# A change to a kernel

A Trainium2 kernel in Tile for eight cores. Each change is traced through the code before it is run; then its result is given, and at the end why.

## The inputs

From the reference program:

~~~python
kernel_name = 'mk_early_fusion_d1_tok_img256_r4_0d6dc0'
~~~

The reference program's inputs, by name, type and shape, before any split over the cores:

~~~text
x: bfloat16 [2, 64, 128, 64]
txt: bfloat16 [2, 128, 64]
L0_tok_W: bfloat16 [64, 1152]
L0_attn_W_qkv: bfloat16 [64, 192]
L0_attn_b_qkv: bfloat16 [192]
L0_attn_W_out: bfloat16 [64, 64]
L0_attn_b_out: bfloat16 [64]
L0_ffn_ln1_w: bfloat16 [64]
L0_ffn_ln2_w: bfloat16 [64]
L0_ffn_wq: bfloat16 [64, 64]
L0_ffn_wk: bfloat16 [32, 64]
L0_ffn_wv: bfloat16 [32, 64]
L0_ffn_wo: bfloat16 [64, 64]
L0_ffn_router_w: bfloat16 [8, 64]
L0_ffn_w1: bfloat16 [8, 170, 64]
L0_ffn_w2: bfloat16 [8, 64, 170]
L0_ffn_w3: bfloat16 [8, 170, 64]
~~~

## The kernel

This version passes the check below. Parts that the changes do not touch are left out, as marked.

~~~python
import numpy as np
import ml_dtypes
from concourse import mybir
import concourse.bass as bass
BF = mybir.dt.bfloat16
F32 = mybir.dt.float32
FR = mybir.dt.float32r
H16 = mybir.dt.float16
I32 = mybir.dt.int32
ET = mybir.EngineType
ALU = mybir.AluOpType
ACTF = mybir.ActivationFunctionType
AX = mybir.AxisListType
GROUPS = [list(range(8))]
NE, HID = 8, 170
ROUNDS = [[0, 2], [1, 3, 7], [4, 5, 6, 8]]
def input_shard_spec():
    return {}
def _width(kb):
    return 144 - 16 * kb
def _tables():
    bf = ml_dtypes.bfloat16
# ... lines 23 to 58 left out
    for i in range(8):
# ... lines 60 to 73 left out
        for k in range(128):
# ... lines 75 to 80 left out
            pc[i, k, 116] = 16 * (k // 2) + 2 * i + k % 2
    return t0, t1, t2, kpos, pc, 1 / fac
SAFE2 = 80.0 ** 2
PAIRS = [(0, 2), (4, 6), (1, 3), (5, 7)]
def kernel(tc, ins, outs):
    nc = tc.nc
    V, S, T, G, SY = nc.vector, nc.scalar, nc.tensor, nc.gpsimd, nc.sync
# ... lines 88 to 98 left out
    MAN = {ET.PE, ET.Activation, ET.DVE}
    redo, redo2 = tc.alloc_semaphore("redo"), tc.alloc_semaphore("redo2")
    with tc.sbuf_pool(name="sb", bufs=1) as sb:
        def tile(name, shape, dt=BF):
            return sb.tile(shape, dt, name=name)
# ... lines 104 to 107 left out
        SHIFT = tile("SHIFT", [128, 1], F32)
        EP38 = tile("EP38", [128, 1], F32)
        FZ = tile("FZ", [128, 512])
# ... lines 111 to 114 left out
        GS = tile("GS", [8, 512])
        MK = tile("MK", [128, 9, 128], F32)
        PC = tile("PC", [128, 120], F32)
        X = tile("X", [128, 2, 16, 64])
        XL = tile("XL", [128, 2, 64])
        TX = tile("TX", [32, 64])
        Wqkv = tile("Wqkv", [64, 192])
        Wout = tile("Wout", [64, 64])
        BQ = tile("BQ", [128, 192])
        BV = tile("BV", [64, 1])
        BO = tile("BO", [64, 1])
        LN = tile("LN", [128, 2])
        WQ3 = tile("WQ3", [128, 64])
        WO = tile("WO", [64, 64])
        RW = tile("RW", [8, 64])
        WA = tile("WA", [128, 8, 2, 64])
        WB = tile("WB", [64, 8, 2, 64])
        W2 = tile("W2", [64, 8, 192])
        WS = tile("WS", [128, 2, 64])
        HT = tile("HT", [128, 3, 128], F32)
        QC = tile("QC", [64, 2, 32])
        YNC = tile("YNC", [64, 2, 2, 128], H16)
        RK = tile("RK", [128, 3, 2, 4, 16], H16)
        RQ = tile("RQ", [128, 3, 2, 2, 4, 16], H16)
        VA = tile("VA", [128, 2, 9, 96], FR)
        ONE = tile("ONE", [128, 1])
        WOP = tile("WOP", [64, 2, 2, 32])
        OUT = tile("OUT", [128, 128])
        OUTC = tile("OUTC", [16, 128])
        PL1 = tile("PL1", [64, 2, 66])
        IDR = tile("IDR", [128, 128], FR)
        IDH = tile("IDH", [128, 128], H16)
        IDF = tile("IDF", [128, 128], F32)
        IDD = tile("IDD", [128, 64], F32)
        ZS = tile("ZS", [64, 64], FR)
        KQ = tile("KQ", [128, 2], F32)
        RHS1 = tile("RHS1", [128, 320], F32)
        RHS2 = tile("RHS2", [64, 192], F32)
        CVO = tile("CVO", [64, 1], F32)
        BQF = tile("BQF", [128, 192], F32)
        WO2 = tile("WO2", [64, 2, 64])
        RWT = tile("RWT", [64, 8], F32)
# ... lines 157 to 159 left out
        with tc.manual_schedule(engines=MAN | {ET.SP}):
# ... lines 161 to 167 left out
            W = ins["L0_tok_W"]
# ... lines 169 to 209 left out
            for nm, s in (("L0_ffn_w1", 0), ("L0_ffn_w3", 1)):
                w = ins[nm].rearrange("(j k) h c -> h j k c", k=2)
                for k in range(2):
                    sl = s if k == 0 else 1 - s
                    SY.dma_start(out=WA[:, k::2, sl, :], in_=w[0:128, :, k, :])
                    SY.dma_start(out=WB[0:42, k::2, sl, :], in_=w[128:170, :, k, :])
            G.tensor_copy(IDR[:], ident)
            G.tensor_copy(IDD[0:64, :], TB1[0:64, 0:64])
            G.tensor_copy(IDD[64:128, :], TB1[64:128, 64:128])
            G.tensor_copy(IDF[:], ident)
            G.tensor_copy(IDH[:], ident)
            G.memset(ONE[:], 1.0)
# ... lines 222 to 230 left out
            G.tensor_copy(WOP[:, :, :, 0:16], WO[:].rearrange("p (g a d) -> p a g d", a=2, g=2))
            G.tensor_copy(ZS[:], TB1[0:64, 256:320])
            pp_cm = tc.psum_pool(name="p1", bufs=1)
            pp = pp_cm.__enter__()
            def pa(shape, dt=F32, tag="a", bufs=2):
                return pp.tile(shape, dt, tag=tag, bufs=bufs, name=tag)
            wtile = [pp.tile([128, 512], F32, tag="warm", bufs=1, name="warm")]
            def warm(*cols):
                for n in cols:
                    T.matmul(wtile[0][:, 0:n], lhsT=FZ[:, 0:128], rhs=FZ[:, 0:n], start=True, stop=True, skip_group_check=True)
            warm(*[512] * 6)
            WP = pa([128, 8, 64])
            WSP = pa([128, 64])
# ... lines 244 to 249 left out
            T.matmul(WSP[64:128, 63:64], lhsT=Wl[:], rhs=Cs[0:18, 0:1], start=True, stop=True)
            warm(512, 512, 256)
            WE = tile("WE", [128, 8, 2, 64])
            S.activation(WE[:, :, 0, :], WP[:], ACTF.Copy, scale=unscale)
            V.scalar_tensor_tensor(WE[:, 0:4, 1, :], in0=WP[:, 0:4], scalar=unscale, in1=WE[:, 0:4, 0, :], op0=ALU.mult, op1=ALU.subtract)
            V.scalar_tensor_tensor(WE[:, 4:8, 1, :], in0=WP[:, 4:8], scalar=unscale, in1=WE[:, 4:8, 0, :], op0=ALU.mult, op1=ALU.subtract)
# ... lines 256 to 258 left out
            HP = [pa([128, 128]), pa([128, 128])]
            def tokens(n, p0, p1):
                for p in range(p0, p1):
                    T.matmul(HP[n][:], lhsT=WE[:, p].rearrange("q a o -> q (a o)"), rhs=X[:, :, 8 * n + p, :], start=p == 0, stop=n == 0 and p == 7)
# ... lines 263 to 275 left out
            tokens(1, 0, 8)
            T.matmul(HP[1][:], lhsT=WS[:].rearrange("q a o -> q (a o)"), rhs=XL[:], start=False, stop=True)
            S.copy(RHS1[:, 128:192], w_ps[:, 128:192])
            TXP = pa([64, 32], BF, tag="w", bufs=2)
# ... lines 280 to 284 left out
            T.matmul(w_psp[:], lhsT=Pd, rhs=Pm, start=True, stop=True)
            warm(512, 512)
            V.tensor_copy(RHS1[:, 192:256], w_ps3[:])
            V.tensor_scalar(RHS1[:, 256:320], w_psp[:], 0.125, None, op0=ALU.mult)
# ... lines 289 to 301 left out
            WQT = tile("WQT", [64, 128], F32)
            lnq = tile("lnq", [64, 1], F32)
            G.tensor_scalar(lnq[:], lnf[0:64, 0:1], 0.25, None, op0=ALU.mult)
            PS1 = [pp.tile([128, 320], F32, tag="tri", bufs=3, name="PS1") for t in range(3)]
# ... lines 306 to 312 left out
            S.activation(sqj[:], PS1[1][:, 256:320], ACTF.Square, accum_out=var[:, 1:2])
            S.activation(r1[:], var[:], ACTF.Ln, bias=EP5[:])
            S.activation(r1[:], r1[:], ACTF.Exp, scale=-0.5)
            w_ps4 = pa([64, 1], tag="w", bufs=2)
            T.matmul(w_ps4[:], lhsT=Wout[:], rhs=BV[:], start=True, stop=True)
            V.tensor_tensor(CVO[:], w_ps4[:], BO[:], op=ALU.add)
            def expert_pe(e2):
                wp = pa([128, 2, 192], BF, tag="w", bufs=2)
                for k in range(2):
                    e = 2 * e2 + k
                    T.transpose(wp[:, k, 0:128], WA[:, e].rearrange("p a c -> p (a c)"), ident)
                    T.transpose(wp[:, k, 128:192], WB[:, e].rearrange("p a c -> p (a c)"), id64)
                return wp
            def expert_copy(e2, wp):
                S.activation(W13[:, 2 * e2:2 * e2 + 2, :], wp[:], ACTF.Copy, scale=lnf[:, 1:2])
            warm(*[512] * 8)
            QKV = tile("QKV", [128, 3, 192], H16)
            S2t = tile("S2t", [128, 3, 2, 64])
# ... lines 331 to 333 left out
            BB = tile("BB", [128, 3, 64], F32)
            for t in range(3):
                S.activation(BB[:, t, :], PS1[t][:, 192:256], ACTF.Copy, scale=r1[:, t:t + 1])
            S.activation(WQT[:, 0:64].rearrange("p (a g d) -> p a g d", a=2, g=2), wt_ps[:, 0:64].rearrange("p (g a d) -> p a g d", a=2, g=2),
                         ACTF.Copy, scale=lnq[:])
            S.activation(WQT[:, 64:128], wt_ps[:, 64:128], ACTF.Copy, scale=lnf[0:64, 0:1])
            for t in range(3):
                V.scalar_tensor_tensor(S2t[:, t, 1, :], in0=QKV[:, t, 64:128], scalar=1.0, in1=QKV[:, t, 64:128], op0=ALU.mult, op1=ALU.mult, accum_out=sums[:, t, 1:2])
# ... lines 342 to 354 left out
            KV = [KVa, KVb]
            for t in range(2):
                for b in range(2):
                    sl = slice(64 * b, 64 * b + 64)
                    T.matmul(KV[b][:, 0:64], lhsT=QKV[sl, t, 128:192], rhs=K2[sl, t, :], start=t == 0, stop=False, skip_group_check=True)
            for b in range(2):
                T.matmul(KV[b][:, 0:64], lhsT=QKV[0:32, 2, 128:192], rhs=K2[0:32, 2 + b, :], start=False, stop=False, skip_group_check=True)
            for t in range(2):
                for b in range(2):
                    sl = slice(64 * b, 64 * b + 64)
                    T.matmul(KV[b][:, 64:65], lhsT=K2s[sl, t, :], rhs=ONE[sl], start=False, stop=False, skip_group_check=True)
            for b in range(2):
                T.matmul(KV[b][:, 64:65], lhsT=K2s[0:32, 2 + b, :], rhs=ONE[0:32], start=False, stop=True, skip_group_check=True)
            V.tensor_copy(PL1[:, 0, 0:65], KVa[:, 0:65])
            S.copy(PL1[:, 1, 0:65], KVb[:, 0:65])
# ... lines 370 to 378 left out
            for t in range(3):
                m = 128 if t < 2 else 32
                T.matmul(h1[t], lhsT=IDD[:], rhs=HT[:, t, 0:m], start=t < 2, stop=False, skip_group_check=True)
                T.matmul(h1[t], lhsT=BB[:, t, :], rhs=IDF[:, 0:m], start=False, stop=False, skip_group_check=True)
            for t in range(3):
                V.scalar_tensor_tensor(S2t[:, t, 0, :], in0=QKV[:, t, 0:64], scalar=1.0, in1=QKV[:, t, 0:64], op0=ALU.mult, op1=ALU.mult, accum_out=sums[:, t, 0:1])
# ... lines 385 to 388 left out
            V.tensor_scalar(den[:], sums[:, :, 0], 1e-7, 1e-12, op0=ALU.add, op1=ALU.mult)
            wp0 = expert_pe(0)
            S.activation(q4s[:], q4s[:], ACTF.Ln, bias=EP38[:])
            S.activation(q4s[:], q4s[:], ACTF.Exp, scale=0.5)
            S.copy(RHS2[:, 0:128], w_ps5[:])
            G.tensor_copy(RHS2[:, 128:192], RHS1[0:64, 256:320])
            expert_copy(0, wp0)
            V.tensor_tensor(den[:], q4s[:], den[:], op=ALU.max)
            V.reciprocal(den[:], den[:])
            Q2 = tile("Q2", [128, 3, 64])
            V.tensor_tensor(Q2[:], S2t[:, :, 0, :], den[:].unsqueeze(2).to_broadcast([128, 3, 64]), op=ALU.mult)
            QTP = pa([64, 3, 128], BF, tag="w")
# ... lines 401 to 407 left out
            for b in range(2):
                for r in range(8):
                    T.matmul(M2P[:, b, :], lhsT=EV1[:, r, 66 * b:66 * b + 64], rhs=Wout[:], start=r == 0, stop=r == 7)
            wp1 = expert_pe(1)
            ss = tile("ss", [64, 2], F32)
            EV1v = EV1[:].rearrange("p r (b f) -> p b r f", b=2)
            V.tensor_reduce(ss[:], EV1v[:, :, :, 64], axis=AX.X, op=ALU.add)
            V.tensor_scalar(ss[:], ss[:], 1e-24, 1152.0, op0=ALU.max, op1=ALU.mult)
            S.activation(ss[:], ss[:], ACTF.Ln)
            S.activation(ss[:], ss[:], ACTF.Exp, scale=-0.5)
            M2 = tile("M2", [64, 2, 64])
            V.tensor_tensor(M2[:], M2P[:], ss[:].unsqueeze(2).to_broadcast([64, 2, 64]), op=ALU.mult)
            for b in range(2):
                m2 = M2[:, b, :]
                for t in range(2):
                    T.matmul(h1[t][:, 64 * b:64 * b + 64], lhsT=m2, rhs=Q2T[:, t, 64 * b:64 * b + 64], start=False, stop=b == 1 and t == 1, skip_group_check=True)
                T.matmul(h1[2], lhsT=m2, rhs=QC[:, b, :], start=False, stop=b == 1, skip_group_check=True)
            H1T = tile("H1T", [64, 3, 128], F32)
            G.memset(H1T[:, 2, 32:128], 0.0)
            V.tensor_scalar(H1T[:, 0, :], H1P[0][:, 0:128], CVO[:, 0:1], None, op0=ALU.add)
            S.activation(H1T[:, 1, :], H1P[1][:], ACTF.Identity, bias=CVO[:, 0:1])
            V.tensor_scalar(H1T[:, 2, 0:32], H1P[0][:, 128:160], CVO[:, 0:1], None, op0=ALU.add)
            expert_copy(1, wp1)
            expert_copy(2, expert_pe(2))
            PS2 = [pp.tile([128, 192], F32, tag="tri", bufs=3, name="PS2") for t in range(3)]
            for t in range(3):
                T.matmul(PS2[t][:], lhsT=H1T[:, t, :], rhs=RHS2[:], start=True, stop=True)
            warm(*[512] * 5)
            var2 = tile("var2", [128, 3], F32)
            r2 = tile("r2", [128, 3], F32)
            sc = tile("sc", [128, 3], F32)
            for t in range(3):
                S.activation(sqj[:], PS2[t][:, 128:192], ACTF.Square, accum_out=var2[:, t:t + 1])
            S.activation(sc[:], var2[:], ACTF.Ln, bias=EP11[:], scale=1.000001)
            S.activation(sc[:], sc[:], ACTF.Exp, scale=-0.5)
            S.activation(r2[:], var2[:], ACTF.Ln, bias=EP5[:])
            S.activation(r2[:], r2[:], ACTF.Exp, scale=-0.5, bias=LN8[:])
            gx = tile("gx", [128, 3, 64], F32)
            rot = tile("rot", [128, 3, 6, 2, 2, 8], F32)
# ... lines 447 to 465 left out
            for t in range(3):
                S.activation(gx[:, t, :], PS2[t][:, 128:192], ACTF.Copy, scale=r2[:, t:t + 1])
            for b in range(1):
                wo_ps = pa([64, 2, 64], BF, tag="w", bufs=2)
# ... lines 470 to 473 left out
            T.transpose(rw_ps[:], RW[:], ident[0:8, 0:8])
            S.activation(RWT[:], rw_ps[:], ACTF.Copy, scale=lnf[0:64, 1:2])
            KTP = [pa([128, 160], H16), pa([128, 128], H16)]
            RKf = RK[:].rearrange("p t g u d -> p t (g u d)")
# ... lines 478 to 480 left out
            PL2 = tile("PL2", [128, 2, 144], H16)
            def by_query(dst, n):
                return dst[:, :, 0:128].rearrange("p b (v n) -> p n b v", n=2)[:, n]
            def by_batch(src):
                return src.rearrange("p (b v) -> p b v", b=2)
            V.tensor_copy(by_query(PL2, 0), by_batch(KTP[0][:, 0:128]))
            S.copy(by_query(PL2, 1), by_batch(KTP[1][:]))
            V.tensor_copy(PL2[:, :, 128:144], by_batch(KTP[0][:, 128:160]))
            EV2 = tile("EV2", [128, 8, 288], H16)
            with tc.collective(replica_groups=GROUPS, shared_outs=[EV2[:]], sems=1) as cc:
                (s2,) = cc.sems
                n = cc.remote_dma_broadcast_einops(EV2[:], PL2[:].rearrange("p a f -> p (a f)"), remote_sem=s2, repeat="R p f -> S p R f")
                cc.wait_inc(s2, n, acquire=[EV2[:]])
            kq2 = tile("kq2", [128, 18, 16], F32)
            n2 = tile("n2", [128, 18], F32)
            G.tensor_tensor(kq2[:, 0:6, :], kf[:].rearrange("p t g d -> p (t g) d"), kf[:].rearrange("p t g d -> p (t g) d"), op=ALU.mult)
            RQv = RQ[:].rearrange("p t a g u d -> p t (a g) u d")
            V.tensor_copy(RQv[:, :, :, 0, :], qf[:])
            S.copy(RQv[:, :, :, 1, :], qf[:])
            V.tensor_tensor(RQv[:, :, :, 2, :], qf[:], RQv[:, :, :, 0, :], op=ALU.subtract)
            V.tensor_reduce(n2[:, 0:6], kq2[:, 0:6, :], axis=AX.X, op=ALU.add)
            G.tensor_tensor(kq2[:, 6:18, :], qf[:].rearrange("p t h d -> p (t h) d"), qf[:].rearrange("p t h d -> p (t h) d"), op=ALU.mult)
            V.tensor_reduce(KQ[:, 0:1], n2[:, 0:6], axis=AX.X, op=ALU.max)
            QT = tile("QT", [128, 2, 2, 144], H16)
            warm(512, 512)
            RQf = RQ[:].rearrange("p t a g u d -> p t a (g u d)")
            QP = [pa([128, 320], H16), pa([128, 256], H16)]
            for a in range(2):
                T.transpose(QP[0][:, 128 * a:128 * a + 128], RQf[:, 0, a, :], IDH[:])
                T.transpose(QP[1][:, 128 * a:128 * a + 128], RQf[:, 1, a, :], IDH[:])
                T.transpose(QP[0][:, 256 + 32 * a:288 + 32 * a], RQf[0:32, 2, a, :], IDH[0:32, 0:32])
            for a in range(2):
                V.tensor_copy(by_query(QT[:, :, a, :], 0), by_batch(QP[0][:, 128 * a:128 * a + 128]))
                S.copy(by_query(QT[:, :, a, :], 1), by_batch(QP[1][:, 128 * a:128 * a + 128]))
                V.tensor_copy(QT[:, :, a, 128:144], by_batch(QP[0][:, 256 + 32 * a:288 + 32 * a]))
            w2q = pa([128, 4, 64], BF, tag="w", bufs=2)
            for j, (ea, eb) in enumerate(PAIRS):
                T.transpose(w2q[0:64, j, :], W2[:, ea, 128:192], id64)
                T.transpose(w2q[64:128, j, :], W2[:, eb, 128:192], id64)
            V.tensor_copy(W2B[:], w2q[:])
            w2p = pa([128, 8, 64], BF, tag="w", bufs=2)
            for e in range(8):
                T.transpose(w2p[:, e, :], W2[:, e, 0:128], id64)
            S.copy(W2A[:], w2p[:])
            expert_copy(3, expert_pe(3))
            warm(512, 512)
            EVK = tile("EVK", [128, 8], F32)
            with tc.collective(replica_groups=GROUPS, shared_outs=[EVK[:]], sems=1) as cc:
                (s4,) = cc.sems
                n = cc.remote_dma_broadcast_einops(EVK[:].unsqueeze(2), KQ[:, 0:1], remote_sem=s4, repeat="R p f -> S p R f")
                cc.wait_inc(s4, n, acquire=[EVK[:]])
            pp_cm.__exit__(None, None, None)
            pp_cm = tc.psum_pool(name="p2", bufs=1)
            pp = pp_cm.__enter__()
            G.memset(VA[:, 0].bitcast(F32), 0.0)
            G.memset(VA[:, 1].bitcast(F32), 0.0)
            G.memset(VA[:, :, :, 16:17].bitcast(F32), 1.0)
            G.memset(VA[:, :, :, 80:81].bitcast(F32), 1.0)
            G.memset(YNC[:], 0.0)
            G.dma_start(out=MK[:].rearrange("p k f -> p (k f)"), in_=kp_d[:, :].to_broadcast([128, 1152]))
            KT = tile("KT", [128, 2, 9, 128], H16)
            def kt_copy(eng, b, k0, k1):
                (eng.copy if eng is S else eng.tensor_copy)(
                    KT[:, b, k0:k1, :].rearrange("p k (r u) -> p k r u", u=16),
                    EV2[:, :, 144 * b + 16 * k0:144 * b + 16 * k1].rearrange("p r (k u) -> p k r u", u=16))
# ... lines 546 to 550 left out
            wtile[0] = pp.tile([128, 512], F32, tag="warm", bufs=1, name="warm")
            YP = [pp.tile([64, 2, 144], F32, name="YP%d" % b) for b in range(2)]
            SP_, PT, OFF = {}, {}, {}
            def scores(b, rd):
                sp = pp.tile([128, 2, 512], F32, name="sp", tag="sp", bufs=2)
                off, offs = 0, []
                for kb in ROUNDS[rd]:
                    w = _width(kb)
                    for g in range(2):
                        T.matmul(sp[:, g, off:off + 2 * w], lhsT=KT[64 * g:64 * g + 64, b, kb, :],
                                 rhs=QT[64 * g:64 * g + 64, b, :, 16 * kb:144], start=True, stop=True)
                    offs.append(off)
                    off += 2 * w
                SP_[b, rd], OFF[b, rd] = sp, (offs, off)
            def probs(b, rd):
                offs, used = OFF[b, rd]
                pt = sb.tile([128, 2, 512], FR, name="pt", tag="pt", bufs=3)
                S.activation(pt[:, :, 0:used], SP_[b, rd][:, :, 0:used], ACTF.Exp, bias=SHIFT[:])
                for kb, o in zip(ROUNDS[rd], offs):
                    blk = pt[:, :, o:o + 2 * _width(kb)].rearrange("p g (a q) -> p g a q", a=2)[:, :, :, 0:16]
                    V.tensor_tensor(blk, blk, PC[:, 98:114].unsqueeze(1).unsqueeze(1).to_broadcast([128, 2, 2, 16]), op=ALU.mult)
                PT[b, rd] = pt
            def values(b):
                vp = pp.tile([128, 9, 32], F32, name="vp", tag="m", bufs=1)
                for kb in range(9):
                    T.matmul(vp[:, kb, :], lhsT=KT[:, b, kb, :], rhs=TB1[:, 320:352], start=True, stop=True)
                V.tensor_copy(VA[:, b].rearrange("p k (g c) -> p k g c", c=16)[:, :, 0::4, :], vp[:].rearrange("p k (g c) -> p k g c", g=2))
            def outputs(b, rd):
                for kb, o in zip(ROUNDS[rd], OFF[b, rd][0]):
                    w = _width(kb)
                    for g in (1, 0):
                        T.matmul(YP[b][0:64 if g else 32, :, 16 * kb:144], lhsT=VA[:, b, kb, 32 * g:32 + 64 * g], rhs=PT[b, rd][:, g, o:o + 2 * w],
                                 start=(kb, g) == (0, 1), stop=(kb, g) == (8, 0), skip_group_check=True)
            YN = tile("YN", [64, 2, 2, 144], H16)
            YS = tile("YS", [64, 2, 2, 144], FR)
            ZR = tile("ZR", [64, 2, 2, 144], F32)
            def normalise(b):
                zpt = pp.tile([64, 2, 144], F32, name="zp", tag="m", bufs=1)
                zp = [zpt[:, 0, :], wtile[0][0:64, 0:144]]
                for a in range(2):
                    V.tensor_copy(YS[:, b, a, :], YP[b][:, a, :])
                    T.matmul(zp[a], lhsT=ZS[:], rhs=YS[:, b, a, :], start=True, stop=True)
                    S.activation(ZR[:, b, a, :], zp[a], ACTF.Ln)
                for a in range(2):
                    S.activation(ZR[:, b, a, :], ZR[:, b, a, :], ACTF.Exp, scale=-1.0)
                    V.tensor_tensor(YN[:, b, a, :], YS[:, b, a, :], ZR[:, b, a, :], op=ALU.mult)
            KQ2 = tile("KQ2", [128, 2], F32)
            kqm = tile("kqm", [1, 2], F32)
            safe = tile("safe", [1, 1], I32)
            order = [(b, rd) for b in range(2) for rd in range(3)]
            scores(*order[0])
            scores(*order[1])
            values(0)
            for k in range(6):
                probs(*order[k])
                if k + 2 < 6:
                    scores(*order[k + 2])
                if k == 1:
                    V.tensor_reduce(n2[:, 6:18], kq2[:, 6:18, :], axis=AX.X, op=ALU.add)
                    V.tensor_reduce(KQ2[:, 1:2], n2[:, 6:18], axis=AX.X, op=ALU.max)
                    V.tensor_reduce(KQ2[:, 0:1], EVK[:], axis=AX.X, op=ALU.max)
                if k == 1:
                    values(1)
                if k == 3:
                    V.tensor_reduce(kqm[:], kqt[:], axis=AX.X, op=ALU.max)
                    V.tensor_tensor(kqm[:, 0:1], kqm[:, 0:1], kqm[:, 1:2], op=ALU.mult)
                    V.tensor_scalar(safe[:], kqm[:, 0:1], SAFE2, None, op0=ALU.is_le)
                if k == 5:
                    is_safe = nc.values_load(safe[:], min_val=0, max_val=1)
                outputs(*order[k])
                if k == 5:
                    normalise(0)
                if k == 2:
                    kqt = pp.tile([1, 2, 128], F32, name="kqt", tag="m", bufs=1)
                    for u in range(2):
                        T.matmul(kqt[:, u, :], lhsT=KQ2[:, u:u + 1], rhs=IDF[:], start=True, stop=True)
            s8 = pp.tile([128, 2, 512], F32, name="s8", tag="sp", bufs=2)
            s8v = s8[:].rearrange("p a (k f) -> p (a k) f", f=128)
            s1_ = pp.tile([128, 288], F32, name="s1_", tag="m", bufs=1)
            MKC = tile("MKC", [16, 9, 128], F32)
            junk = tile("junk", [128, 8, 128], F32)
            RM = [tile("RM0", [128, 2, 4, 2], F32), tile("RMC", [16, 2, 4, 2], F32)]
            NM = [tile("NM0", [128, 2, 4], F32), tile("NMC", [16, 2, 4], F32)]
            NMT = tile("NMT", [4, 2, 144], F32)
            NB = tile("NB", [128, 2, 2, 2, 144], F32)
            ptr = tile("ptr", [128, 2, 512], FR)
            count = [0]
            def do(eng, method, *args, wait=True, **kw):
                if count[0] and wait:
                    eng.wait_ge(redo, count[0])
                getattr(eng, method)(*args, **kw).then_inc(redo, 1)
                count[0] += 1
            count2 = [0]
            def do2(eng, method, *args, wait=True, **kw):
                if count2[0] and wait:
                    eng.wait_ge(redo2, count2[0])
                getattr(eng, method)(*args, **kw).then_inc(redo2, 1)
                count2[0] += 1
            with tc.If(is_safe < 1):
                with tc.tile_critical(name="rowmax"):
# ... lines 651 to 653 left out
                    for b in range(2):
                        for g in range(2):
                            sl = slice(64 * g, 64 * g + 64)
                            for a in range(2):
                                for u, (q0, m, mk) in enumerate(((0, 128, MK), (128, 16, MKC))):
                                    for h in range(2):
                                        do(T, "matmul", s8[0:m, h, :], lhsT=QT[sl, b, a, q0:q0 + m], rhs=KT[sl, b, 4 * h:4 * h + 4, :], start=True, stop=True, wait=h == 0)
                                    do(T, "matmul", s1_[0:m, 0:128], lhsT=QT[sl, b, a, q0:q0 + m], rhs=KT[sl, b, 8, :], start=True, stop=True, wait=False)
                                    do(V, "tensor_tensor_reduce", junk[0:m], s8v[0:m], mk[0:m, 0:8, :], 1.0, -3.0e38, ALU.add, ALU.max, RM[u][:, a, 2 * b + g, 0:1])
                                    do(V, "tensor_tensor_reduce", junk[0:m, 0, :], s1_[0:m, 0:128], mk[0:m, 8, :], 1.0, -3.0e38, ALU.add, ALU.max, RM[u][:, a, 2 * b + g, 1:2])
                    s1v = s1_[0:4, :].rearrange("p (a q) -> p a q", a=2)
                    for u, (q0, m) in enumerate(((0, 128), (128, 16))):
                        do(V, "tensor_reduce", NM[u][:], RM[u][:], axis=AX.X, op=ALU.max, negate=True)
                        for a in range(2):
                            do(T, "matmul", s1v[:, a, q0:q0 + m], lhsT=NM[u][:, a, :], rhs=IDF[0:m, 0:m], start=True, stop=True)
                    do(V, "tensor_copy", NMT[:], s1v)
                    for b in range(2):
                        for g in range(2):
                            do(T, "matmul", s8[:, g, 0:288], lhsT=IDF[0:4, 2 * b + g:2 * b + g + 1].to_broadcast([4, 128]), rhs=NMT[:], start=True, stop=True)
                        do(V, "tensor_copy", NB[:, b].rearrange("p g a q -> p g (a q)"), s8[:, :, 0:288])
            with tc.If(is_safe < 1):
                with tc.tile_critical(name="redo"):
                    for b, rd in order:
                        offs, used = OFF[b, rd]
                        for k, (kb, o) in enumerate(zip(ROUNDS[rd], offs)):
                            w = _width(kb)
                            for g in range(2):
                                do2(T, "matmul", s8[:, g, o:o + 2 * w], lhsT=KT[64 * g:64 * g + 64, b, kb, :],
                                    rhs=QT[64 * g:64 * g + 64, b, :, 16 * kb:144], start=True, stop=True, wait=k == 0 and g == 0)
                        for kb, o in zip(ROUNDS[rd], offs):
                            sv = s8[:, :, o:o + 2 * _width(kb)].rearrange("p g (a q) -> p g a q", a=2)
                            do2(V, "tensor_tensor", sv, sv, NB[:, b, :, :, 16 * kb:144], op=ALU.add)
                        do2(V, "tensor_scalar", s8[:, :, 0:used], s8[:, :, 0:used], 0.0, None, op0=ALU.min)
                        do2(S, "activation", ptr[:, :, 0:used], s8[:, :, 0:used], ACTF.Exp)
                        for kb, o in zip(ROUNDS[rd], offs):
                            blk = ptr[:, :, o:o + 2 * _width(kb)].rearrange("p g (a q) -> p g a q", a=2)[:, :, :, 0:16]
                            do2(V, "tensor_tensor", blk, blk, PC[:, 98:114].unsqueeze(1).unsqueeze(1).to_broadcast([128, 2, 2, 16]), op=ALU.mult)
                        for k, (kb, o) in enumerate(zip(ROUNDS[rd], offs)):
                            w = _width(kb)
                            for g in (1, 0):
                                do2(T, "matmul", YP[b][0:64 if g else 32, :, 16 * kb:144], lhsT=VA[:, b, kb, 32 * g:32 + 64 * g], rhs=ptr[:, g, o:o + 2 * w],
                                    start=(kb, g) == (0, 1), stop=(kb, g) == (8, 0), skip_group_check=True, wait=k == 0 and g == 1)
                    s2v = s1_[0:64, :].rearrange("p (a q) -> p a q", a=2)
                    do2(V, "tensor_copy", YS[:, 0], YP[0][:])
                    do2(T, "matmul", s2v, lhsT=ZS[:], rhs=YS[:, 0], start=True, stop=True)
                    do2(S, "activation", ZR[:, 0], s2v, ACTF.Ln)
                    do2(S, "activation", ZR[:, 0], ZR[:, 0], ACTF.Exp, scale=-1.0)
                    do2(V, "tensor_tensor", YN[:, 0], YS[:, 0], ZR[:, 0], op=ALU.mult)
            normalise(1)
            for b in range(2):
                V.tensor_copy(YNC[:, b, :, 16 * b:16 * b + 16], YN[:, b, :, 128:144])
            op_ = pp.tile([128, 3, 64], F32, name="op_", tag="m", bufs=1)
            for n in range(2):
                for b in range(2):
                    for a in range(2):
                        T.matmul(op_[64 * b:64 * b + 64, n, :], lhsT=YN[:, b, a, n:128:2], rhs=WO2[:, a, :], start=a == 0, stop=a == 1, skip_group_check=True)
            for b in range(2):
                for a in range(2):
                    T.matmul(op_[:, 2, :], lhsT=YNC[:, b, a, :], rhs=WO2[:, a, :], start=(a, b) == (0, 0), stop=(a, b) == (1, 1), skip_group_check=True)
            xr = tile("xr", [128, 3, 64], F32)
            V.tensor_tensor(xr[:], op_[:], gx[:], op=ALU.add)
            pp_cm.__exit__(None, None, None)
            pp_cm = tc.psum_pool(name="p3", bufs=1)
            pp = pp_cm.__enter__()
            xrc = tile("xrc", [32, 64], FR)
            G.tensor_copy(xrc[:], xr[0:32, 2, :])
            wtile[0] = pp.tile([128, 2, 512], F32, name="hp", tag="hp", bufs=2)[:, 0, :]
            warm(512)
            sq = tile("sq", [128, 3, 64], F32)
            var3 = tile("var3", [128, 3], F32)
            for t in range(3):
                V.scalar_tensor_tensor(sq[:, t, :], in0=xr[:, t, :], scalar=1.0, in1=xr[:, t, :], op0=ALU.mult, op1=ALU.mult, accum_out=var3[:, t:t + 1])
            S.activation(var3[:], var3[:], ACTF.Ln, bias=EP6[:], scale=1.0 / 64)
            S.activation(var3[:], var3[:], ACTF.Exp, scale=-0.5)
            S.preload_act_table_set("silu_and_others")
            warm(512)
            fl = tile("fl", [128, 3, 64], F32)
            V.tensor_tensor(fl[:], xr[:], var3[:].unsqueeze(2).to_broadcast([128, 3, 64]), op=ALU.mult)
            acc = pp.tile([128, 4, 64], F32, name="acc")
            for t in range(2):
                T.matmul(acc[:, t, :], lhsT=H1T[0:64, t, :], rhs=IDF[0:64, 0:64], start=t == 0, stop=False, skip_group_check=True)
            for u in range(2):
                T.matmul(acc[0:16, 2 + u, :], lhsT=H1T[0:64, 2, u:32:2], rhs=IDF[0:64, 0:64], start=False, stop=False, skip_group_check=True)
            ftp = [pp.tile([64, 160], F32, name="ftp0", tag="a", bufs=3), pp.tile([64, 128], F32, name="ftp1", tag="a", bufs=3)]
            T.transpose(ftp[0][:, 0:128], fl[:, 0, :], IDF[:])
            T.transpose(ftp[0][:, 128:160], fl[0:32, 2, :], IDF[0:32, 0:32])
            T.transpose(ftp[1][:], fl[:, 1, :], IDF[:])
            for u in range(2):
                T.matmul(acc[0:16, 2 + u, :], lhsT=IDR[0:32, u:32:2], rhs=xrc[:], start=False, stop=False, skip_group_check=True)
            FT2 = tile("FT2", [128, 288])
            FTR = tile("FTR", [64, 3, 128], F32)
            G.memset(FTR[:, 2, :], 0.0)
            V.tensor_copy(FTR[:, 0, :], ftp[0][:, 0:128])
            V.tensor_copy(FTR[:, 2, 0:32], ftp[0][:, 128:160])
            S.copy(FT2[0:64, 128:256], ftp[1][:])
            S.copy(FT2[64:128, 128:256], ftp[1][:])
            V.tensor_copy(FTR[:, 1, :], ftp[1][:])
            for h in range(2):
                sl = slice(64 * h, 64 * h + 64)
                S.copy(FT2[sl, 0:128], ftp[0][:, 0:128])
                S.copy(FT2[sl, 256:288], ftp[0][:, 128:160])
            LP = pp.tile([128, 3, 8], F32, name="LP", tag="a", bufs=3)
            for t in (0, 2, 1):
                T.matmul(LP[:, t, :], lhsT=FTR[:, t, :], rhs=RWT[:], start=True, stop=True)
            mx = tile("mx", [128, 3, 8], F32)
            for t in range(3):
                V.max(mx[:, t, :], LP[:, t, :])
            E = tile("E", [128, 3, 8], F32)
            EM = tile("EM", [128, 3, 8], F32)
            sa = tile("sa", [128, 3], F32)
            se = tile("se", [128, 3], F32)
            V.tensor_tensor(E[:], LP[:], mx[:, :, 0:1].to_broadcast([128, 3, 8]), op=ALU.subtract)
            S.activation(E[:], E[:], ACTF.Tanh, scale=0.5)
            V.tensor_scalar(EM[:], E[:], -1.0, 1.0, op0=ALU.mult, op1=ALU.add)
            V.reciprocal(EM[:], EM[:])
            V.scalar_tensor_tensor(E[:], in0=E[:], scalar=1.0, in1=EM[:], op0=ALU.add, op1=ALU.mult)
            for t in range(3):
                V.scalar_tensor_tensor(EM[:, t, :], in0=LP[:, t, :], scalar=mx[:, t, 1:2], in1=E[:, t, :], op0=ALU.is_ge, op1=ALU.mult, accum_out=sa[:, t:t + 1])
            V.tensor_reduce(se[:], E[:], axis=AX.X, op=ALU.add)
            V.scalar_tensor_tensor(sa[:], in0=se[:], scalar=1e-9, in1=sa[:], op0=ALU.mult, op1=ALU.add)
            V.reciprocal(sa[:], sa[:])
            wg = tile("wg", [128, 3, 8])
            V.tensor_tensor(wg[:], EM[:], sa[:].unsqueeze(2).to_broadcast([128, 3, 8]), op=ALU.mult)
            chunks = [("A", e) for e in range(8)] + [("B", 0), ("B", 2), ("B", 1), ("B", 3)]
            GF = tile("GF", [128, 4, 288])
            WGT = tile("WGT", [8, 288])
            def parts_of(c):
                kind, idx = chunks[c]
                return [(idx, 0, 128)] if kind == "A" else [(PAIRS[idx][0], 0, 64), (PAIRS[idx][1], 64, 64)]
            SIL, HPS = {}, {}
            def up(c):
                hp = pp.tile([128, 2, 512], F32, name="hp", tag="hp", bufs=2)
                for u in range(2):
                    lo = 0 if chunks[c + u][0] == "A" else 128
                    for e, q0, m in parts_of(c + u):
                        bb = 0 if e % 2 == 0 else 64
                        T.matmul(hp[q0:q0 + m, u, 0:288], lhsT=W13[bb:bb + 64, e, lo:lo + m], rhs=FT2[bb:bb + 64, :], start=True, stop=True)
                sil = sb.tile([128, 2, 288], BF, name="sil", tag="sil", bufs=3)
                S.activation(sil[:], hp[:, :, 0:288], ACTF.Silu)
                SIL[c], SIL[c + 1] = sil[:, 0, :], sil[:, 1, :]
            def gate(j):
                gp = pp.tile([128, 288], F32, name="gp", tag="a", bufs=3)
                T.matmul(gp[:], lhsT=GS[:, 128 * j:128 * j + 128], rhs=WGT[:], start=True, stop=True)
                V.tensor_tensor(GF[:, j, :], FT2[:], gp[:], op=ALU.mult)
            H3, HH = {}, {}
            def lin(c):
                h3s = [pp.tile([128, 288], F32, name="h3", tag="a", bufs=3) for u in range(2)]
                jobs = [[], []]
                for u in range(2):
                    lo = 0 if chunks[c + u][0] == "A" else 128
                    for e, q0, m in parts_of(c + u):
                        bb = 64 if e % 2 == 0 else 0
                        jobs[u].append((h3s[u][q0:q0 + m, :], W13[bb:bb + 64, e, lo:lo + m], GF[bb:bb + 64, e // 2, :]))
                for pair in zip(*jobs):
                    for o, w, r in pair:
                        T.matmul(o, lhsT=w, rhs=r, start=True, stop=True)
                for u in range(2):
                    hh = sb.tile([128, 288], BF, name="hh", tag="hh", bufs=4)
                    V.tensor_tensor(hh[:], SIL[c + u], h3s[u][:], op=ALU.mult)
                    HH[c + u] = hh
            def down(c):
                kind, idx = chunks[c]
                w2 = W2A[:, idx, :] if kind == "A" else W2B[:, idx, :]
                hh = HH[c]
                for t in range(2):
                    T.matmul(acc[:, t, :], lhsT=hh[:, 128 * t:128 * t + 128], rhs=w2, start=False, stop=c == 11, skip_group_check=True)
                for u in range(2):
                    T.matmul(acc[0:16, 2 + u, :], lhsT=hh[:, 256 + u:288:2], rhs=w2, start=False, stop=c == 11, skip_group_check=True)
            up(0)
            up(2)
            wtile[0] = pp.tile([128, 512], F32, name="wt", tag="a", bufs=3)
            warm(*[512] * 3)
            wgp = pp.tile([8, 288], BF, name="wgp", tag="a", bufs=3)
            for t in range(2):
                T.transpose(wgp[:, 128 * t:128 * t + 128], wg[:, t, :], ident)
            T.transpose(wgp[:, 256:288], wg[0:32, 2, :], ident[0:32, 0:32])
            V.tensor_copy(WGT[:], wgp[:])
            gate(0)
            gate(1)
            lin(0)
            for c in range(2, 12, 2):
                if c in (2, 4):
                    gate(c // 2 + 1)
                if c + 2 < 12:
                    up(c + 2)
                lin(c)
                down(c - 2)
                down(c - 1)
            down(10)
            down(11)
            V.tensor_tensor(OUT[:], acc[:, 0:2, :].rearrange("p n c -> p (n c)"), xr[:, 0:2, :].rearrange("p n c -> p (n c)"), op=ALU.add)
            S.copy(OUTC[:], acc[0:16, 2:4, :].rearrange("p n c -> p (n c)"))
            pp_cm.__exit__(None, None, None)
            EV3 = tile("EV3", [128, 8, 128])
            EVC = tile("EVC", [16, 8, 128])
            with tc.collective(replica_groups=GROUPS, shared_outs=[EV3[:], EVC[:]], sems=1) as cc:
                (s3,) = cc.sems
# ... lines 851 to 859 left out
~~~

## The check

Each version is built for the chip and then run in the instruction-level simulator with its race detector on. The run must end, and the outputs must be finite and agree with the reference within bounds. A version can fail by a data race, a semaphore race, a deadlock, NaN or inf, wrong values, a read of memory that it has not written, or a refusal by the build. The simulator fills memory that was never written with NaN and refuses most reads of bytes that still belong to an earlier tile. Tile gives a tile its slot at its first write; tiles of one tag take their slots in the order in which the code first writes them, while other ready work may be reordered; a deadlock over slots is found when the kernel is built.

## Change 1, to the kernel above

~~~diff
--- before.py
+++ after.py
@@ -502,7 +502,8 @@
             G.tensor_tensor(kq2[:, 6:18, :], qf[:].rearrange("p t h d -> p (t h) d"), qf[:].rearrange("p t h d -> p (t h) d"), op=ALU.mult)
             V.tensor_reduce(KQ[:, 0:1], n2[:, 0:6], axis=AX.X, op=ALU.max)
             QT = tile("QT", [128, 2, 2, 144], H16)
-            warm(512, 512)
+            expert_copy(3, expert_pe(3))
+            warm(512)
             RQf = RQ[:].rearrange("p t a g u d -> p t a (g u d)")
             QP = [pa([128, 320], H16), pa([128, 256], H16)]
             for a in range(2):
@@ -522,7 +523,6 @@
             for e in range(8):
                 T.transpose(w2p[:, e, :], W2[:, e, 0:128], id64)
             S.copy(W2A[:], w2p[:])
-            expert_copy(3, expert_pe(3))
             warm(512, 512)
             EVK = tile("EVK", [128, 8], F32)
             with tc.collective(replica_groups=GROUPS, shared_outs=[EVK[:]], sems=1) as cc:
@@ -584,15 +584,22 @@
             YN = tile("YN", [64, 2, 2, 144], H16)
             YS = tile("YS", [64, 2, 2, 144], FR)
             ZR = tile("ZR", [64, 2, 2, 144], F32)
-            def normalise(b):
+            def normalise_a(b):
+                for a in range(2):
+                    V.tensor_copy(YS[:, b, a, :], YP[b][:, a, :])
+            def normalise_b(b):
                 zpt = pp.tile([64, 2, 144], F32, name="zp", tag="m", bufs=1)
                 zp = [zpt[:, 0, :], wtile[0][0:64, 0:144]]
                 for a in range(2):
-                    V.tensor_copy(YS[:, b, a, :], YP[b][:, a, :])
                     T.matmul(zp[a], lhsT=ZS[:], rhs=YS[:, b, a, :], start=True, stop=True)
+                return zp
+            def normalise_c(b, zp):
+                for a in range(2):
                     S.activation(ZR[:, b, a, :], zp[a], ACTF.Ln)
                 for a in range(2):
                     S.activation(ZR[:, b, a, :], ZR[:, b, a, :], ACTF.Exp, scale=-1.0)
+            def normalise_d(b):
+                for a in range(2):
                     V.tensor_tensor(YN[:, b, a, :], YS[:, b, a, :], ZR[:, b, a, :], op=ALU.mult)
             KQ2 = tile("KQ2", [128, 2], F32)
             kqm = tile("kqm", [1, 2], F32)
@@ -617,9 +624,19 @@
                     V.tensor_scalar(safe[:], kqm[:, 0:1], SAFE2, None, op0=ALU.is_le)
                 if k == 5:
                     is_safe = nc.values_load(safe[:], min_val=0, max_val=1)
+                if k == 4:
+                    normalise_a(0)
+                if k == 5:
+                    normalise_c(0, zp_0)
                 outputs(*order[k])
+                if k == 4:
+                    zp_0 = normalise_b(0)
                 if k == 5:
-                    normalise(0)
+                    normalise_a(1)
+                    zp_1 = normalise_b(1)
+                    normalise_c(1, zp_1)
+                    normalise_d(0)
+                    normalise_d(1)
                 if k == 2:
                     kqt = pp.tile([1, 2, 128], F32, name="kqt", tag="m", bufs=1)
                     for u in range(2):
@@ -694,12 +711,12 @@
                                 do2(T, "matmul", YP[b][0:64 if g else 32, :, 16 * kb:144], lhsT=VA[:, b, kb, 32 * g:32 + 64 * g], rhs=ptr[:, g, o:o + 2 * w],
                                     start=(kb, g) == (0, 1), stop=(kb, g) == (8, 0), skip_group_check=True, wait=k == 0 and g == 1)
                     s2v = s1_[0:64, :].rearrange("p (a q) -> p a q", a=2)
-                    do2(V, "tensor_copy", YS[:, 0], YP[0][:])
-                    do2(T, "matmul", s2v, lhsT=ZS[:], rhs=YS[:, 0], start=True, stop=True)
-                    do2(S, "activation", ZR[:, 0], s2v, ACTF.Ln)
-                    do2(S, "activation", ZR[:, 0], ZR[:, 0], ACTF.Exp, scale=-1.0)
-                    do2(V, "tensor_tensor", YN[:, 0], YS[:, 0], ZR[:, 0], op=ALU.mult)
-            normalise(1)
+                    for b in range(2):
+                        do2(V, "tensor_copy", YS[:, b], YP[b][:])
+                        do2(T, "matmul", s2v, lhsT=ZS[:], rhs=YS[:, b], start=True, stop=True)
+                        do2(S, "activation", ZR[:, b], s2v, ACTF.Ln)
+                        do2(S, "activation", ZR[:, b], ZR[:, b], ACTF.Exp, scale=-1.0)
+                        do2(V, "tensor_tensor", YN[:, b], YS[:, b], ZR[:, b], op=ALU.mult)
             for b in range(2):
                 V.tensor_copy(YNC[:, b, :, 16 * b:16 * b + 16], YN[:, b, :, 128:144])
             op_ = pp.tile([128, 3, 64], F32, name="op_", tag="m", bufs=1)
@@ -718,7 +735,6 @@
             xrc = tile("xrc", [32, 64], FR)
             G.tensor_copy(xrc[:], xr[0:32, 2, :])
             wtile[0] = pp.tile([128, 2, 512], F32, name="hp", tag="hp", bufs=2)[:, 0, :]
-            warm(512)
             sq = tile("sq", [128, 3, 64], F32)
             var3 = tile("var3", [128, 3], F32)
             for t in range(3):
@@ -726,20 +742,15 @@
             S.activation(var3[:], var3[:], ACTF.Ln, bias=EP6[:], scale=1.0 / 64)
             S.activation(var3[:], var3[:], ACTF.Exp, scale=-0.5)
             S.preload_act_table_set("silu_and_others")
-            warm(512)
             fl = tile("fl", [128, 3, 64], F32)
             V.tensor_tensor(fl[:], xr[:], var3[:].unsqueeze(2).to_broadcast([128, 3, 64]), op=ALU.mult)
             acc = pp.tile([128, 4, 64], F32, name="acc")
             for t in range(2):
                 T.matmul(acc[:, t, :], lhsT=H1T[0:64, t, :], rhs=IDF[0:64, 0:64], start=t == 0, stop=False, skip_group_check=True)
-            for u in range(2):
-                T.matmul(acc[0:16, 2 + u, :], lhsT=H1T[0:64, 2, u:32:2], rhs=IDF[0:64, 0:64], start=False, stop=False, skip_group_check=True)
             ftp = [pp.tile([64, 160], F32, name="ftp0", tag="a", bufs=3), pp.tile([64, 128], F32, name="ftp1", tag="a", bufs=3)]
             T.transpose(ftp[0][:, 0:128], fl[:, 0, :], IDF[:])
             T.transpose(ftp[0][:, 128:160], fl[0:32, 2, :], IDF[0:32, 0:32])
             T.transpose(ftp[1][:], fl[:, 1, :], IDF[:])
-            for u in range(2):
-                T.matmul(acc[0:16, 2 + u, :], lhsT=IDR[0:32, u:32:2], rhs=xrc[:], start=False, stop=False, skip_group_check=True)
             FT2 = tile("FT2", [128, 288])
             FTR = tile("FTR", [64, 3, 128], F32)
             G.memset(FTR[:, 2, :], 0.0)
@@ -755,6 +766,10 @@
             LP = pp.tile([128, 3, 8], F32, name="LP", tag="a", bufs=3)
             for t in (0, 2, 1):
                 T.matmul(LP[:, t, :], lhsT=FTR[:, t, :], rhs=RWT[:], start=True, stop=True)
+            for u in range(2):
+                T.matmul(acc[0:16, 2 + u, :], lhsT=H1T[0:64, 2, u:32:2], rhs=IDF[0:64, 0:64], start=False, stop=False, skip_group_check=True)
+            for u in range(2):
+                T.matmul(acc[0:16, 2 + u, :], lhsT=IDR[0:32, u:32:2], rhs=xrc[:], start=False, stop=False, skip_group_check=True)
             mx = tile("mx", [128, 3, 8], F32)
             for t in range(3):
                 V.max(mx[:, t, :], LP[:, t, :])
@@ -822,14 +837,17 @@
             up(0)
             up(2)
             wtile[0] = pp.tile([128, 512], F32, name="wt", tag="a", bufs=3)
-            warm(*[512] * 3)
+            warm(*[512] * 5)
             wgp = pp.tile([8, 288], BF, name="wgp", tag="a", bufs=3)
             for t in range(2):
                 T.transpose(wgp[:, 128 * t:128 * t + 128], wg[:, t, :], ident)
             T.transpose(wgp[:, 256:288], wg[0:32, 2, :], ident[0:32, 0:32])
+            wtile[0] = pp.tile([128, 2, 512], F32, name="hp", tag="hp", bufs=2)[:, 0, :]
+            warm(512)
             V.tensor_copy(WGT[:], wgp[:])
             gate(0)
             gate(1)
+            warm(512, 512)
             lin(0)
             for c in range(2, 12, 2):
                 if c in (2, 4):
~~~

### Trace

1. The diff, hunk by hunk.
 - a: `expert_copy(3, expert_pe(3))` moves ahead of the QP transposes (pool p1, tag "w", `W13[:, 6:8, :]`); one `warm` is dropped there.
 - b: its old call goes.
 - c: `normalise` is split into four functions: YS, the zp tiles (tag "m" and the p2 `wtile`), ZR and YN.
 - d: those functions are called at k=4 and k=5, for b=1 too, ahead of the `If`.
 - e: the "redo" critical block recomputes YS, ZR and YN for both b (`redo2`, `s2v`); `normalise(1)` after it goes.
 - f: in p3 two `warm(512)` calls go, and the `acc[0:16, 2 + u, :]` matmuls move behind LP.
 - g: five warms on "wt", a new tile of tag "hp" with one warm, then two more before `lin(0)`.

2. Hunk a, slots. Tag "w" has two slots. The printed first writes around the move are wo_ps, rw_ps, wp3, w2q, w2p, where before wp3 came last. wp3 needs the slot of wo_ps or an earlier tile; the printed reader of rw_ps is `S.activation(RWT[:], rw_ps[:], ...)`, and those of wo_ps are in left-out lines ahead of the move. w2q waits at worst for rw_ps, and w2p for wp3, which `expert_copy` releases on ScalarE. Could PE wait for ScalarE while ScalarE waits for a later PE instruction? `expert_copy(3)` needs only wp3's four transposes, issued ahead of QP. The ScalarE work before it, `S.copy(RQv[:, :, :, 1, :], qf[:])`, needs qf and no QP. There is no cycle.

3. Hunk a, data. wp is [128, 2, 192] bf16, 768 bytes, within a bank. The operands for e=6 and e=7 are WA, WB and lnf, the tiles read by experts 0 to 5 earlier. `W13[:, 6:8, :]` is first used by `up`, in p3, so the earlier write leaves the data alike.

4. Hunks c and d, names. `zp_0` is bound at k=4 by `zp_0 = normalise_b(0)` and used at k=5 by `normalise_c(0, zp_0)`; `zp_1` is bound and used within k=5. `order` is (0,0),(0,1),(0,2),(1,0),(1,1),(1,2), so k=2 issues the last matmuls into YP[0], and `outputs(5)` the last into YP[1]. `normalise_a(0)` at k=4 and `normalise_a(1)` after `outputs(5)` therefore read complete sums.

5. Tag "m", one slot. First writes now run vp(0), vp(1) at k=1, kqt at k=2, zp_0 at k=4, zp_1 at k=5, s1_ in the `If`, then op_. Is kqt's reader behind zp_0's first write? It is `V.tensor_reduce(kqm[:], kqt[:], ...)` at k=3, so it precedes it. zp_0's reader is the Ln at k=5, issued before `normalise_b(1)`. ScalarE reaches that Ln after probs(5), which needs scores(5), issued at k=3. PE can wait on it safely. zp_1's last reader is the Ln in `normalise_c(1, zp_1)`, ahead of the `If`.

6. The second half of zp is `wtile[0][0:64, 0:144]`, shared by both batches. zp_0 is written at k=4, read by Ln at k=5, and rewritten by `normalise_b(1)` after that read in program order. All these are accesses to one traced tile, so a wait is generated for the write after the read. zpt and wtile are separate tiles, hence separate banks.

7. Bank use while b=0 is normalised. VectorE copies YP[0] during k=4 while PE writes YP[1]. Each YP is 2*144*4 = 1152 bytes, padded to its own bank. The p2 total stays warm 1, YP 2, sp 4, m 1: eight banks. The PSUM collision rule of the Trainium skill concerns the same bank and quadrant, which these do not share.

8. YN: `normalise_d(0)` and `normalise_d(1)` run on VectorE after both Exp passes; each multiplies YS[:, b] by ZR[:, b], slices of that b alone. Values equal the old form. `values_load` at k=5 still follows the write of `safe` at k=3.

9. Hunk e, stale data. With `is_safe < 1`, YP[1] is recomputed in the critical block. Since `normalise(1)` no longer follows, does anything refresh YN[:, 1]? The new `for b in range(2)` does: YS[:, b], s2v, ZR[:, b], YN[:, b]. With the branch not taken, YN from step 8 stands. Both paths leave YN complete before `V.tensor_copy(YNC[...], YN[:, b, :, 128:144])`.

10. Hunk e, semaphore. `do2` waits `redo2 >= count2` and then adds 1. Each b uses 18 score matmuls, 9 adds, 3 mins, 3 exps, 9 multiplies and 18 output matmuls: 60, so 120 in all. The first YS copy waits for 120, the s2v matmul for 121, Ln 122, Exp 123, multiply 124; for b=1 the copy waits for 125, and the matmul for 126. That matmul overwrites s2v after the b=0 Ln, which was increment 123. Every wait requires all increments issued so far, so no other increment can satisfy it early. Total 130.

11. Hunk e, edges of the block. The first touches of YP[1], YS[:, 1], ZR[:, 1] and YN[:, 1] in the block now follow accesses outside it. These are accesses to traced tiles, entering the atomic block as those of b=0 do; the semaphore generation for such blocks covers tiles, not chosen slices. op_ reads YN on PE after the block and takes the slot of s1_ after the block's last use.

12. Hunk f, a tile with no write. `wtile[0] = pp.tile([128, 2, 512], ..., tag="hp")` at the p3 start now has no warm and is replaced by "wt" before the next warm. Does it hold a slot up(0) or up(2) needs? A slot is given at the first write, and this tile has none. It is never read either.

13. Hunk f, accumulation. `acc[:, 0, :]` with start clears the bank's bits on all four quadrants; t=1 writes columns 64 to 127. The moved H1T matmuls write columns 128 to 255 with start=False: bits clear, so they overwrite. The xrc matmuls then add. Do LP's starts, now in between, clear acc's bits? LP has tag "a", another bank, and the Trainium skill states that the zero region is the one bank holding the output. The first `down` still comes later, so the sums match. xrc is written by `G.tensor_copy` long before.

14. Hunk g, slots. "hp": up(0), up(2), the warm tile, up(4), up(6). The warm tile waits for the Silu of up(0), already issued on ScalarE with only that hp as its input. Its last accessor is `warm(512, 512)` before `lin(0)`, on PE ahead of up(4). up(4) waits for the Silu of up(2); up(6) for the warm tile. No cycle arises.

15. Hunk g, tag "a", three slots: ftp0, ftp1, LP, wt, wgp, gp0, gp1. gp0 needs LP's slot, whose readers precede `wg` on VectorE, and gp1 needs wt, finished by PE itself. wgp is read by the WGT copy, which depends on no hp warm. p3 remains hp 4, acc 1, a 3: eight banks. The warm output of 512 fp32 is one bank, and nobody reads it.

16. Weighing. No fault was met. The riskiest new access is the pre-`If` YN[:, 1], closed on the recompute path by `do2(V, "tensor_tensor", YN[:, b], ...)` inside the b loop; the tightest slot order, zp_0 to zp_1, closes on the Ln at k=5. Residual doubt lies in builder handling of the unwritten hp tile. The forecast is that the version passes.

Verdict before the run: it passes the check (chance of passing: 87 in 100).

### Result

The version passed the check.

## Why change 1 passed

A near version read memory that it had not written, or went out of bounds:

~~~text
concourse.bass_interp.WorkerFailure: Worker process crashed during simulation: 1 (exit code 1), 2 (exit code 1), 3 (exit code 1), 4 (exit code 1), 5 (exit code 1), 6 (exit code 1), 7 (exit code 1), 8 (exit code 1)
Worker 1 raised RuntimeError: Attempt to read data for sbuf tensor W13_156 (id: 59) accessed memory that's uninitialized
(The other workers' errors are in this exception's `raised`, and on stderr.)
~~~

From that version to this one:

~~~diff
--- before.py
+++ after.py
@@ -503,4 +503,6 @@
             V.tensor_reduce(KQ[:, 0:1], n2[:, 0:6], axis=AX.X, op=ALU.max)
             QT = tile("QT", [128, 2, 2, 144], H16)
+            expert_copy(3, expert_pe(3))
+            warm(512)
             RQf = RQ[:].rearrange("p t a g u d -> p t a (g u d)")
             QP = [pa([128, 320], H16), pa([128, 256], H16)]
~~~

The call that fills the last quarter of `W13` is moved, and that is where this version could most easily have broken. `expert_copy(e2, wp)` writes `W13[:, 2 * e2:2 * e2 + 2, :]`, so experts 6 and 7 are written only by `expert_copy(3, expert_pe(3))`. Later `up` reads `W13[bb:bb + 64, e, lo:lo + m]` as `lhsT` for every e from 0 to 7, and `lin` does the same.

Change 1 deletes the call after `S.copy(W2A[:], w2p[:])` and puts it back after `QT = tile("QT", ...)`. It stays inside pool p1, with tag "w" and its inputs `WA`, `WB` and `lnf`, and far ahead of p3.

The near version lacks exactly the added call and one `warm(512)`. Its old call is gone as well, so `W13[:, 6:8, :]` has no writer, and all eight workers crashed; the one error printed, that of worker 1, names "sbuf tensor W13_156" as "uninitialized". The warm writes only its own PSUM tile, so the call is what matters. The message does not name the reading instruction; the first is likely the matmul of `up` for expert 6 or 7.

The deciding rule, a written source for every byte of the weights that a matmul reads, is the check's; the message shows it for `W13`.

On a chip. No chip run of this version is shown, and a pass in the simulator leaves that open.

The trace in hindsight. The forecast was right. Step 3 decided it: it names `W13[:, 6:8, :]` and places the write ahead of `up`. One step is incomplete. Step 2 says `S.copy(RQv[:, :, :, 1, :], qf[:])` is "The ScalarE work before it"; in the printed code that copy does precede the call, but so do `S.copy(by_query(PL2, 1), ...)` and others, so it is not the only such work; none needs QP, and the finding holds. Recounted: 60 increments per batch, 120, then 130; eight banks in p2 and p3. Step 2 rests partly on left-out lines for wo_ps. The pass settles the doubt over the unwritten hp tile for the build and simulator.

To carry over. When a change moves a call that fills one slice of a shared weight tile, check that the deleted call has its replacement, and that this still writes every index the later loops read.
